# Layer-norm centring, scaling and the second residual add moved from the Vector engine to GpSimd in a hand-synchronised transformer layer

A Trainium2 kernel in raw Bass, reviewed for correctness before it was run.

## The reference

~~~python
import numpy as np
import jax
import jax.numpy as jnp
def _softmax(x, axis=-1):
    return jax.nn.softmax(x, axis=axis)
def _gelu(x):
    return jax.nn.gelu(x, approximate=True)
def _silu(x):
    return jax.nn.silu(x)
def _sigmoid(x):
    return jax.nn.sigmoid(x)
def _layernorm(x, axis=-1, eps=1e-05):
    m = jnp.mean(x, axis=axis, keepdims=True)
    v = jnp.var(x, axis=axis, keepdims=True)
    return (x - m) / jnp.sqrt(v + eps)
def _scatter_add(tgt, idx, src, axis=0):
    return tgt.at[idx].add(src)
def _segment_sum(src, seg, n):
    return jax.ops.segment_sum(src, seg, n)
kernel_name = 'mk_early_fusion_embed_d1_tok_img512_r4_3cd7f2'
def setup_inputs(seed: int=0):
    np.random.seed(seed)
    _w = jnp.asarray
    def _rec_inputs():
        import jax
        import jax.numpy as jnp
        _rk = jax.random.key(seed)
        x = -0.000356955 + 1 * jax.random.normal(jax.random.fold_in(_rk, 1), (8, 3, 224, 224), jnp.float32)
        x_txt = jax.random.randint(jax.random.fold_in(_rk, 51), (8, 512), 0, 12564, jnp.int32)
        return (x, x_txt)
    x, x_txt = _rec_inputs()
    def _L0_tok_setup():
        import jax, jax.numpy as jnp
        import numpy as np
        key = jax.random.key(seed)
        k1, k2, k3 = jax.random.split(key, 3)
        B, C, H, W = (128, 3, 224, 224)
        E, p = (128, 16)
        K = C * p * p
        img = jax.random.normal(k1, (B, C, H, W), dtype=jnp.float32)
        w = jax.random.normal(k2, (E, K), dtype=jnp.float32) * (1.0 / np.sqrt(K))
        b = jax.random.normal(k3, (E,), dtype=jnp.float32)
        return {'img': img, 'w': w, 'b': b, 'patch_size': p}
    _L0_tok_all = _L0_tok_setup()
    _L0_tok_in = {k: v for k, v in _L0_tok_all.items() if k in ('w', 'b')}
    del _L0_tok_all
    def _L0_txt_setup():
        import jax, jax.numpy as jnp
        import numpy as np
        VOCAB = 50257
        D_MODEL = 128
        B, S = (4, 1024)
        key = jax.random.key(seed)
        k_ids, k_w = jax.random.split(key)
        token_ids = jax.random.randint(k_ids, (B, S), 0, VOCAB, dtype=jnp.int64 if jax.config.jax_enable_x64 else jnp.int32)
        w = jax.random.truncated_normal(k_w, -3.0, 3.0, (VOCAB, D_MODEL), dtype=jnp.float32)
        return {'token_ids': token_ids, 'w': w}
    _L0_txt_all = _L0_txt_setup()
    _L0_txt_in = {k: v for k, v in _L0_txt_all.items() if k in ('w',)}
    del _L0_txt_all
    def _L0_attn_setup():
        import jax, jax.numpy as jnp
        import numpy as np
        DIM = 128
        HEADS = 8
        HEAD_DIM = DIM // HEADS
        def sinusoidal_pe(length, d_model):
            pos = jnp.arange(length, dtype=jnp.float32)[:, None]
            div = jnp.exp(jnp.arange(0, d_model, 2, dtype=jnp.float32) * (-jnp.log(jnp.float32(10000.0)) / d_model))
            ang = pos * div
            return jnp.stack([jnp.sin(ang), jnp.cos(ang)], axis=-1).reshape(length, d_model)
        def relative_shift(pos_score):
            B, H, N, M = pos_score.shape
            padded = jnp.pad(pos_score, ((0, 0), (0, 0), (0, 0), (1, 0)))
            padded = padded.reshape(B, H, M + 1, N)
            return padded[:, :, 1:].reshape(B, H, N, M)
        key = jax.random.key(seed)
        ks = jax.random.split(key, 7)
        B, N = (8, 256)
        s = lambda fan: 1.0 / np.sqrt(fan)
        x = jax.random.normal(ks[0], (B, N, DIM), dtype=jnp.float32)
        Wqkv = jax.random.normal(ks[1], (DIM, 3 * DIM), dtype=jnp.float32) * s(DIM)
        Wpos = jax.random.normal(ks[2], (DIM, DIM), dtype=jnp.float32) * s(DIM)
        xav = np.sqrt(6.0 / (HEADS + HEAD_DIM))
        u_bias = jax.random.uniform(ks[3], (HEADS, HEAD_DIM), dtype=jnp.float32, minval=-xav, maxval=xav)
        v_bias = jax.random.uniform(ks[4], (HEADS, HEAD_DIM), dtype=jnp.float32, minval=-xav, maxval=xav)
        Wproj = jax.random.normal(ks[5], (DIM, DIM), dtype=jnp.float32) * s(DIM)
        bproj = jax.random.normal(ks[6], (DIM,), dtype=jnp.float32) * 0.01
        return {'x': x, 'Wqkv': Wqkv, 'Wpos': Wpos, 'u_bias': u_bias, 'v_bias': v_bias, 'Wproj': Wproj, 'bproj': bproj}
    _L0_attn_all = _L0_attn_setup()
    _L0_attn_in = {k: v for k, v in _L0_attn_all.items() if k in ('Wqkv', 'Wpos', 'u_bias', 'v_bias', 'Wproj', 'bproj')}
    del _L0_attn_all
    def _L0_ffn_setup():
        import jax, jax.numpy as jnp
        import numpy as np
        def _haar_dwt2(x):
            a = x[:, ::2, ::2]
            b = x[:, ::2, 1::2]
            c = x[:, 1::2, ::2]
            d = x[:, 1::2, 1::2]
            ll = (a + b + c + d) * 0.5
            lh = (a + b - c - d) * 0.5
            hl = (a - b + c - d) * 0.5
            hh = (a - b - c + d) * 0.5
            return (ll, lh, hl, hh)
        def _haar_idwt2(ll, lh, hl, hh):
            a = (ll + lh + hl + hh) * 0.5
            b = (ll + lh - hl - hh) * 0.5
            c = (ll - lh + hl - hh) * 0.5
            d = (ll - lh - hl + hh) * 0.5
            B, H2, W2 = ll.shape
            out = jnp.zeros((B, 2 * H2, 2 * W2), ll.dtype)
            out = out.at[:, ::2, ::2].set(a)
            out = out.at[:, ::2, 1::2].set(b)
            out = out.at[:, 1::2, ::2].set(c)
            out = out.at[:, 1::2, 1::2].set(d)
            return out
        def _interp_linear_last(x, m):
            n = x.shape[-1]
            pos = jnp.linspace(0.0, 1.0, m, dtype=x.dtype) * (n - 1)
            i0 = jnp.clip(jnp.floor(pos).astype(jnp.int32), 0, n - 2)
            w = pos - i0.astype(x.dtype)
            return x[..., i0] * (1.0 - w) + x[..., i0 + 1] * w
        key = jax.random.key(seed)
        k0, k1, k2 = jax.random.split(key, 3)
        b, f, c, hidden = (128, 64, 128, 512)
        x = jax.random.normal(k0, (b, f, c), dtype=jnp.float32)
        fc1_w = jax.random.normal(k1, (hidden, c), dtype=jnp.float32) * 0.02
        fc1_b = jnp.zeros((hidden,), dtype=jnp.float32)
        fc2_w = jax.random.normal(k2, (c // 2, hidden), dtype=jnp.float32) * 0.02
        fc2_b = jnp.zeros((c // 2,), dtype=jnp.float32)
        return {'x': x, 'fc1_w': fc1_w, 'fc1_b': fc1_b, 'fc2_w': fc2_w, 'fc2_b': fc2_b}
    _L0_ffn_all = _L0_ffn_setup()
    _L0_ffn_in = {k: v for k, v in _L0_ffn_all.items() if k in ('fc1_w', 'fc1_b', 'fc2_w', 'fc2_b')}
    del _L0_ffn_all
    return {'x': x, 'x_txt': x_txt, 'L0_tok_w': _L0_tok_in['w'], 'L0_tok_b': _L0_tok_in['b'], 'L0_txt_w': _L0_txt_in['w'], 'L0_attn_Wqkv': _L0_attn_in['Wqkv'], 'L0_attn_Wpos': _L0_attn_in['Wpos'], 'L0_attn_u_bias': _L0_attn_in['u_bias'], 'L0_attn_v_bias': _L0_attn_in['v_bias'], 'L0_attn_Wproj': _L0_attn_in['Wproj'], 'L0_attn_bproj': _L0_attn_in['bproj'], 'L0_ffn_fc1_w': _L0_ffn_in['fc1_w'], 'L0_ffn_fc1_b': _L0_ffn_in['fc1_b'], 'L0_ffn_fc2_w': _L0_ffn_in['fc2_w'], 'L0_ffn_fc2_b': _L0_ffn_in['fc2_b']}
def reference(x, x_txt, L0_tok_w, L0_tok_b, L0_txt_w, L0_attn_Wqkv, L0_attn_Wpos, L0_attn_u_bias, L0_attn_v_bias, L0_attn_Wproj, L0_attn_bproj, L0_ffn_fc1_w, L0_ffn_fc1_b, L0_ffn_fc2_w, L0_ffn_fc2_b):
    import jax
    import jax.numpy as jnp
    def _L0_tok_ref(img, w, b, patch_size):
        import jax, jax.numpy as jnp
        import numpy as np
        B, C, H, W = img.shape
        p = patch_size
        Hp, Wp = (H // p, W // p)
        S = Hp * Wp
        patches = img.reshape(B, C, Hp, p, Wp, p)
        patches = patches.transpose(0, 2, 4, 1, 3, 5).reshape(B, S, C * p * p)
        out = jnp.einsum('bsk,ek->bse', patches, w) + b
        return out
    def _L0_txt_ref(token_ids, w):
        import jax, jax.numpy as jnp
        import numpy as np
        VOCAB = 50257
        D_MODEL = 128
        B, S = (4, 1024)
        return jnp.take(w, token_ids, axis=0)
    def _L0_attn_ref(x, Wqkv, Wpos, u_bias, v_bias, Wproj, bproj):
        import jax, jax.numpy as jnp
        import numpy as np
        DIM = 128
        HEADS = 8
        HEAD_DIM = DIM // HEADS
        def sinusoidal_pe(length, d_model):
            pos = jnp.arange(length, dtype=jnp.float32)[:, None]
            div = jnp.exp(jnp.arange(0, d_model, 2, dtype=jnp.float32) * (-jnp.log(jnp.float32(10000.0)) / d_model))
            ang = pos * div
            return jnp.stack([jnp.sin(ang), jnp.cos(ang)], axis=-1).reshape(length, d_model)
        def relative_shift(pos_score):
            B, H, N, M = pos_score.shape
            padded = jnp.pad(pos_score, ((0, 0), (0, 0), (0, 0), (1, 0)))
            padded = padded.reshape(B, H, M + 1, N)
            return padded[:, :, 1:].reshape(B, H, N, M)
        B, N, C = x.shape
        scale = HEAD_DIM ** (-0.5)
        qkv = (x @ Wqkv).reshape(B, N, 3, HEADS, HEAD_DIM)
        q = qkv[:, :, 0].transpose(0, 2, 1, 3)
        k = qkv[:, :, 1].transpose(0, 2, 1, 3)
        v = qkv[:, :, 2].transpose(0, 2, 1, 3)
        pe = sinusoidal_pe(N, C)
        p = (pe @ Wpos).reshape(N, HEADS, HEAD_DIM)
        content = jnp.einsum('bhnd,bhmd->bhnm', q + u_bias[None, :, None, :], k)
        pos_score = jnp.einsum('bhnd,mhd->bhnm', q + v_bias[None, :, None, :], p)
        pos_score = relative_shift(pos_score)
        attn = jax.nn.softmax((pos_score + content) * scale, axis=-1)
        out = jnp.einsum('bhnm,bhmd->bhnd', attn, v).transpose(0, 2, 1, 3).reshape(B, N, C)
        return out @ Wproj + bproj
    def _L0_ffn_ref(x, fc1_w, fc1_b, fc2_w, fc2_b):
        import jax, jax.numpy as jnp
        import numpy as np
        def _haar_dwt2(x):
            a = x[:, ::2, ::2]
            b = x[:, ::2, 1::2]
            c = x[:, 1::2, ::2]
            d = x[:, 1::2, 1::2]
            ll = (a + b + c + d) * 0.5
            lh = (a + b - c - d) * 0.5
            hl = (a - b + c - d) * 0.5
            hh = (a - b - c + d) * 0.5
            return (ll, lh, hl, hh)
        def _haar_idwt2(ll, lh, hl, hh):
            a = (ll + lh + hl + hh) * 0.5
            b = (ll + lh - hl - hh) * 0.5
            c = (ll - lh + hl - hh) * 0.5
            d = (ll - lh - hl + hh) * 0.5
            B, H2, W2 = ll.shape
            out = jnp.zeros((B, 2 * H2, 2 * W2), ll.dtype)
            out = out.at[:, ::2, ::2].set(a)
            out = out.at[:, ::2, 1::2].set(b)
            out = out.at[:, 1::2, ::2].set(c)
            out = out.at[:, 1::2, 1::2].set(d)
            return out
        def _interp_linear_last(x, m):
            n = x.shape[-1]
            pos = jnp.linspace(0.0, 1.0, m, dtype=x.dtype) * (n - 1)
            i0 = jnp.clip(jnp.floor(pos).astype(jnp.int32), 0, n - 2)
            w = pos - i0.astype(x.dtype)
            return x[..., i0] * (1.0 - w) + x[..., i0 + 1] * w
        b, f, c = x.shape
        ll, lh, hl, hh = _haar_dwt2(x)
        ll_up = _interp_linear_last(ll, c)
        h = jax.nn.gelu(jnp.einsum('bfc,hc->bfh', ll_up, fc1_w) + fc1_b, approximate=False)
        ll_new = jnp.einsum('bfh,oh->bfo', h, fc2_w) + fc2_b
        return _haar_idwt2(ll_new, lh, hl, hh)
    h = _L0_tok_ref(x, L0_tok_w, L0_tok_b, 16)
    h = jnp.concatenate([h, _L0_txt_ref(x_txt, L0_txt_w)], axis=1)
    h = h + _L0_attn_ref(_layernorm(h, axis=-1), L0_attn_Wqkv, L0_attn_Wpos, L0_attn_u_bias, L0_attn_v_bias, L0_attn_Wproj, L0_attn_bproj)
    h = h + _L0_ffn_ref(_layernorm(h, axis=-1), L0_ffn_fc1_w, L0_ffn_fc1_b, L0_ffn_fc2_w, L0_ffn_fc2_b)
    return h
_drawn_inputs = setup_inputs
def setup_inputs(seed=0):
    import zlib
    import numpy as np
    out = dict(_drawn_inputs(seed))
    spreads = {'L0_ffn_fc1_b': (0.0, 0.8), 'L0_ffn_fc2_b': (0.0, 0.284)}
    factors = {'L0_attn_v_bias': 3.536,
     'L0_attn_bproj': 6.121,
     'L0_ffn_fc1_w': 4.712,
     'L0_ffn_fc2_w': 3.995}
    for name, (base, spread) in spreads.items():
        noise = np.random.default_rng([zlib.crc32(name.encode()), seed]).standard_normal(out[name].shape)
        drawn = base * np.exp(spread * noise) if base else spread * noise
        out[name] = jnp.asarray(drawn.astype(out[name].dtype))
    for name, factor in factors.items():
        out[name] = (out[name] * factor).astype(out[name].dtype)
    return out
~~~

## The kernel before

This version passed the check below.

Parts that the change does not touch are left out, as marked.

~~~python
from contextlib import ExitStack
import concourse.bass as bass
from concourse import mybir
F32 = mybir.dt.float32
BF16 = mybir.dt.bfloat16
I32 = mybir.dt.int32
ALU = mybir.AluOpType
ACT = mybir.ActivationFunctionType
AXIS_X = mybir.AxisListType.X
BATCH = 8
CH = 128
HEADS = 8
DH = CH // HEADS
IMG = 196
TXT = 512
SEQ = IMG + TXT
TILES = 6
TP = SEQ // TILES
HALF = SEQ // 2
KP = 6
HID = 512
LOW = CH // 2
EPS = 1e-5
SCALE = DH**-0.5
GROUP = 4
ROWS = 120
STEPS = 6
SLOTS = 6
Q_RUNS = ((0, 3), (0, 2), (0, 1))
K_RUNS = ((0, 3), (1, 2), (2, 1))
RUNS = len(Q_RUNS)
Q_PLACE = (0, 1, 2)
K_PLACE = (2, 1, 0)
PLACES = (Q_PLACE, K_PLACE)
PACKED = SLOTS * DH
EXTRA = 3
VW = 32
UNITS = HEADS // GROUP
def rows_of(t):
    return min(ROWS, SEQ - t * ROWS)
class Tally:
    def __init__(self, sem, per, before=0):
        self.sem, self.per, self.before, self.n = sem, per, before, 0
    def start(self, it):
        self.base, self.n = it * self.per + self.before, 0
    def inc(self, instruction):
        instruction.then_inc(self.sem, 1)
        self.n += 1
        return self.base + self.n
    def close(self):
        assert self.n == self.per, (self.n, self.per)
def alone(eng):
    eng.nop(nofuse=True)
def tiles3(ap, width):
    return ap[:, :, 0:3 * width].rearrange("p a (b c) -> p a b c", b=3)
def spread(ap, n):
    return ap.unsqueeze(2).broadcast_to([ap.shape[0], ap.shape[1], n])
def spread_to(ap, shape, axis):
    return ap.unsqueeze(axis).broadcast_to(shape)
SIDE = {"emb": 1, "emb_turn": 2, "norm_turn": 2, "proj": 4, "v": 2, "heads": 3, "back": 2, "out": 2,
        "low": 1, "fc1": 4, "fc2": 1}
HALF_TILES = TILES // 2
CHUNKS = HID // 128
LOWS = TILES // 2
SPLITS = (0, 1)
SPLIT_Q, SPLIT_K = SPLITS
SLOTS_U = STEPS * GROUP
SLOTS_B = UNITS * SLOTS_U
HALF_Q = STEPS // 2 * ROWS
STEPS_B = UNITS * STEPS
THIRD = 2 * GROUP
THIRDS_U = SLOTS_U // THIRD
THIRDS_B = UNITS * THIRDS_U
LAG = 2
PV_FROM = 2
COLS = 2 * ROWS
PAIR = 2
RAW_RING = 4
PAIRS_B = SLOTS_B // PAIR
SHIFT_RING = 3
PRESETS = RAW_RING + 2 * UNITS
AT_PROJ = (0, 1, 2, 3)
AT_HEADS = (9, 10, 11)
AT_BACK = (13, 14)
AT_OUT = (16, 17)
AT_LOW = 27
AT_FC1 = (28, 30, 32, 33)
AT_EMB = (34, 35)
AT_EMB_TURN = (36, 37)
AT_FC2 = (38, 39, 40, 41, 42, 43)
AT_V = (44, 45)
AT_NORM_TURN = (46, 47)
AT_FIRST = (2, 5)
AT_REST = (3, 6)
AT_SECOND = (4, 7)
AT_LAST = (5, 8)
AT_FIN_MEAN, AT_FIN_CENTER, AT_FIN_SQUARE, AT_FIN_VAR, AT_FIN_NORM, AT_FIN_LOW = 18, 19, 20, 22, 24, 25
AT_GELU = 34
AT_MEAN, AT_CENTER, AT_SQUARE, AT_VAR, AT_NORM = 38, 39, 40, 41, 44
def count(b, per, n):
    value = b * per + n
    return None if isinstance(value, int) and value <= 0 else value
def exists(b, n=0, per=1):
    return not isinstance(b, int) or 0 <= b * per + n < BATCH * per
def layer(nc, io, out):
    dram = {name: nc.dram_tensor("scratch_" + name, shape, dt, kind="Internal").ap() for name, shape, dt in (
        ("qk", (BATCH, 2, 3, CH, SEQ), BF16),
        ("pos", (3, CH, SEQ), BF16),
        ("bias", (3, HEADS, SEQ), BF16),
        ("raw", (UNITS, GROUP, SEQ * (SEQ + 1)), F32),
    )}
    with ExitStack() as ctx:
        def sb(name, shape, dt=F32):
            return ctx.enter_context(nc.sbuf_tensor("s_" + name, shape, dt))
        def psum(name, shape, dt=F32):
            return ctx.enter_context(nc.psum_tensor(name, shape, dt))
        def sem(name):
            return ctx.enter_context(nc.semaphore(name))
# ... lines 119 to 152 left out
        h, h_next, h_now = (sb(name, [TP, TILES, CH]) for name in ("h", "h_next", "h_now"))
        total, mean, var, rstd = (sb(f"{x}", [TP, TILES]) for x in ("total", "mean", "var", "rstd"))
        normed_all = sb("normed", [128, TILES, CH])
        normed = normed_all[0:TP]
        normed_t = sb("normed_t", [CH, SEQ])
        heads_all = sb("heads", [128, TILES, CH])
        heads = heads_all[0:TP]
        q_x = normed_all[:].rearrange("p j c -> p (j c)")[:, 0:SEQ]
        k_x = heads_all[:].rearrange("p j c -> p (j c)")[:, 0:SEQ]
# ... lines 162 to 166 left out
        v_rows = sb("v_rows", [TP, TILES, CH])
        fin_h = sb("fin_h", [TP, TILES, CH])
        inv = sb("inv", [TP, 4 * GROUP])
        fin_total, fin_mean, fin_var, fin_rstd = (sb(f"fin_{x}", [TP, TILES]) for x in
                                                  ("total", "mean", "var", "rstd"))
        low = sb("low", [TP, LOWS, LOW])
        low_t = sb("low_t", [LOW, LOWS * TP])
# ... lines 174 to 206 left out
        pos_projected, up_done, up_ok = (sem(x) for x in ("pos_projected", "up_done", "up_ok"))
        mean_step, centered_ok, squared, var_ok, rstd_ok, normed_ok = (sem(x) for x in (
            "mean_step", "centered_ok", "squared", "var_ok", "rstd_ok", "normed_ok"))
        h_kept, h_moved = sem("h_kept"), sem("h_moved")
        bias_made, bias_step, bias_parted = sem("bias_made"), sem("bias_step"), sem("bias_parted")
# ... lines 212 to 216 left out
        v_spread = sem("v_spread")
        biased, fin_step, fin_centered, fin_squared, fin_var_ok, fin_rstd_ok, fin_normed = (sem(x) for x in (
            "biased", "fin_step", "fin_centered", "fin_squared", "fin_var_ok", "fin_rstd_ok", "fin_normed"))
        var_step = sem("var_step")
        low_ok, both_ok, activated, result_ok = (sem(x) for x in (
            "low_ok", "both_ok", "activated", "result_ok"))
        def reached(job, b, i=0):
            return count(b, SIDE[job], i + 1)
        block = ctx.enter_context(nc.Block())
        @block.sync
        def _(sp):
            def load_pack(dst, src, runs, heads, at, arrived):
                rows = src.rearrange("s (d h) n -> (s d) h n", h=HEADS)
                s = 0
# ... lines 231 to 234 left out
            def load_q(b, g, half):
                used_by = SLOTS_U * (g - UNITS) + SLOTS_U // 2 * (half + 1)
                if (used := count(b, SLOTS_B, used_by)) is not None:
                    sp.wait_ge(key_scored, used)
                    alone(sp)
# ... lines 240 to 244 left out
            def load_k(b, g):
                if (used := count(b, SLOTS_B, SLOTS_U * (g - 1))) is not None:
                    sp.wait_ge(key_scored, used)
                    alone(sp)
# ... lines 249 to 252 left out
            def load_shifted(b, k):
                g, t = k // STEPS % UNITS, k % STEPS
                if (used := count(b, SLOTS_B, GROUP * (k - SHIFT_RING + 1))) is not None:
                    sp.wait_ge(turned, used)
                alone(sp)
# ... lines 258 to 286 left out
            def batch(b):
                for k in range(STEPS_B):
                    if exists(b, (k + SHIFT_RING - 1) // STEPS, UNITS):
                        load_shifted(b, k + SHIFT_RING - 1)
                    if k == 0 and not (isinstance(b, int) and b == 0):
                        load_q(b, 1, 1)
                    if k == 1:
# ... lines 294 to 302 left out
            batch(0)
            with sp.Fori(1, BATCH - 2) as b:
                batch(b)
            batch(BATCH - 2)
            batch(BATCH - 1)
        @block.gpsimd
        def _(pool):
            def gather(b):
                if (used := reached("emb", b - 1)) is not None:
                    pool.wait_ge(filled["emb"], used)
                alone(pool)
                pool.dma_start(patches[:], io["patches"][b]).then_inc(patches_in, 16)
                if (used := count(b, 16 * TILES, 0)) is not None:
                    pool.wait_ge(gathered, used)
                alone(pool)
                pool.dma_start(index[:], io["index"][b]).then_inc(index_in, 16)
                if (used := count(b, 1, 0)) is not None:
                    pool.wait_ge(centered_ok, used)
                    pool.wait_ge(h_kept, used)
                pool.wait_ge(index_in, count(b, 16, 16))
                alone(pool)
                for j in range(TILES):
                    pool.indirect_dma_start(
                        h[:, j, :], None, io["table"],
                        bass.IndirectOffsetOnAxis(ap=index[:, j:j + 1], axis=0),
                    ).then_inc(gathered, 16)
            def keep_h(b):
                pool.wait_ge(emptied["emb_turn"], reached("emb_turn", b, 1))
                if (used := count(b, 1, 0)) is not None:
                    pool.wait_ge(h_moved, used)
                alone(pool)
                pool.tensor_copy(h_next[:], h[:]).then_inc(h_kept, 1)
            def move_h(b):
                pool.wait_ge(h_kept, count(b, 1, 1))
                if (used := count(b, 1, 0)) is not None:
                    pool.wait_ge(biased, used)
                alone(pool)
# ... lines 340 to 348 left out
            def spread_v(b, g):
                pool.wait_ge(emptied["v"], reached("v", b, 1))
                if (used := count(b, THIRDS_B, THIRDS_U * (g - 1))) is not None:
                    pool.wait_ge(weighed, used)
                alone(pool)
                pool.tensor_copy(v_ones[g][:, :, :, 0:DH],
                                 v_rows[:, :, g * GROUP * DH:(g + 1) * GROUP * DH]
                                 .rearrange("p j (h d) -> p j h d", h=GROUP)).then_inc(v_spread, 1)
            def add_bias(b):
                pool.wait_ge(h_moved, count(b, 1, 1))
                pool.tensor_tensor(fin_h[:], h_now[:], spread_to(b_proj[:], [TP, TILES, CH], 1),
                                   ALU.add).then_inc(biased, 1)
            def store_result(b):
                pool.wait_ge(result_ok, count(b, 1, 1))
                alone(pool)
                pool.dma_start(out[b].rearrange("(p j) c -> p j c", j=TILES), fin_h[:]
                               ).then_inc(result_stored, 16)
                pool.wait_ge(result_stored, count(b, 16, 16))
            def rstd_of_front(b):
                inverse_root(b, var, var_ok, rstd, rstd_ok)
            def rstd_of_finish(b):
                inverse_root(b, fin_var, fin_var_ok, fin_rstd, fin_rstd_ok)
            pool.memset(minus_half[:], -0.5).then_inc(half_set, 1)
            gather(0)
            for i in range(RAW_RING):
                pool.memset(raw[i][:, :, 0:1], 0.0).then_inc(presets, 1)
            for g in range(UNITS):
                pool.memset(v_ones[g][:], 1.0).then_inc(presets, 1)
            pool.wait_ge(third_part, 1)
            pool.dma_start(dram["pos"].rearrange("s c n -> c s n"), parts[1][:]).then_inc(pos_stored, 16)
            keep_h(0)
            pool.wait_ge(half_set, 1)
            rstd_of_front(0)
            gather(1)
            store_parts(0, SPLIT_Q)
            store_parts(0, SPLIT_K)
            spread_v(0, 0)
            rstd_of_front(1)
            pool.wait_ge(finish_consts_in, 16 * 7)
            def batch(b):
                before, next_, after = exists(b - 1), exists(b + 1), exists(b + 2)
                if before:
                    add_bias(b - 1)
                move_h(b)
                if next_:
                    keep_h(b + 1)
                if after:
                    gather(b + 2)
                if next_:
                    store_parts(b + 1, SPLIT_Q)
                spread_v(b, 1)
                if next_:
                    store_parts(b + 1, SPLIT_K)
                if before:
                    rstd_of_finish(b - 1)
                if after:
                    rstd_of_front(b + 2)
                if before:
                    store_result(b - 1)
                if next_:
                    spread_v(b + 1, 0)
            batch(0)
            with pool.Fori(1, BATCH - 2) as b:
                batch(b)
            batch(BATCH - 2)
            batch(BATCH - 1)
            add_bias(BATCH - 1)
            rstd_of_finish(BATCH - 1)
            store_result(BATCH - 1)
        @block.tensor
        def _(pe):
            side = {"emptied": None}
            def fill(job, b, i=0):
                if side["emptied"] is not None:
                    pe.wait_ge(*side["emptied"])
                side["emptied"] = (emptied[job], reached(job, b, i))
            def embed(b, half):
                if half == 0:
                    fill("emb", b)
                    pe.wait_ge(patches_in, count(b, 16, 16))
# ... lines 429 to 442 left out
            def turn_normed(b, a):
                fill("norm_turn", b, a)
                pe.wait_ge(normed_ok, count(b, 1, 1))
                for i in range(3):
                    last = pe.transpose(three(TP)[:, i, :], normed[:, 3 * a + i, :], ident[0:TP, 0:TP])
                last.then_inc(filled["norm_turn"], 1)
            def project(b, i):
# ... lines 450 to 461 left out
            def turn_heads(b, c):
                fill("heads", b, c)
                pe.wait_ge(out_read, count(b, THIRDS_B, THIRDS_B))
                for i in range(2):
                    for g in range(UNITS):
                        at = (i * UNITS + g) * 128
                        last = pe.transpose(ps_side[0:TP, at:at + 128], out_t[g][:, 2 * c + i:SEQ:TILES], ident[:])
                last.then_inc(filled["heads"], 1)
            def turn_back(b, a):
                fill("back", b, a)
                pe.wait_ge(emptied["heads"], reached("heads", b, 2))
                for i in range(3):
                    last = pe.transpose(three(TP)[:, i, :], heads[:, 3 * a + i, :], ident[0:TP, 0:TP])
                last.then_inc(filled["back"], 1)
            def project_out(b, a):
# ... lines 477 to 482 left out
            def turn_low(b):
                fill("low", b)
                pe.wait_ge(low_ok, count(b, 1, 1))
                alone(pe)
                for s in range(LOWS):
# ... lines 488 to 504 left out
            def score_positions(b, n):
                g, t, hh = n // SLOTS_U % UNITS, n // GROUP % STEPS, n % GROUP
                if t in (0, STEPS // 2) and hh == 0:
                    pe.wait_ge(q_in[g][t // (STEPS // 2)], count(b, 16 * RUNS, 16 * RUNS * (n // SLOTS_B + 1)))
                if (used := count(b, SLOTS_B, n)) is not None:
                    pe.wait_ge(pos_read, used)
                rows = rows_of(t)
# ... lines 512 to 515 left out
            def score_keys(b, n):
                g, t, hh = n // SLOTS_U, n // GROUP % STEPS, n % GROUP
                if t == 0 and hh == 0:
                    pe.wait_ge(k_in[g], count(b, 16 * RUNS, 16 * RUNS))
                if (used := count(b, SLOTS_B, n)) is not None:
                    pe.wait_ge(summed, used)
                rows = rows_of(t)
# ... lines 523 to 526 left out
            def turn(b, n):
                t, hh = n // GROUP % STEPS, n % GROUP
                rows = rows_of(t)
                pe.wait_ge(lowered, count(b, SLOTS_B, n + 1))
                if (used := count(b, SLOTS_B, n)) is not None:
                    pe.wait_ge(expd, used)
                for j in range(TILES):
# ... lines 534 to 537 left out
            def weigh(b, m, j):
                u = m // THIRDS_U
                cols_ = rows_of(m * 2 % STEPS) + rows_of(m * 2 % STEPS + 1)
                if j == 0:
                    pe.wait_ge(expd, count(b, SLOTS_B, THIRD * (m + 1)))
                    if (used := count(b, THIRDS_B, m)) is not None:
                        pe.wait_ge(out_read, used)
                    pe.wait_ge(v_spread, count(b, UNITS, u + 1))
# ... lines 546 to 643 left out
        def _(act):
# ... lines 645 to 650 left out
            def square(b):
                act.wait_ge(centered_ok, count(b, 1, 1))
                act.activation(squares, normed, ACT.Square).then_inc(squared, 1)
            def take_normed(b, a):
                act.wait_ge(filled["norm_turn"], reached("norm_turn", b, a))
# ... lines 656 to 688 left out
            def fin_square(b):
                act.wait_ge(fin_centered, count(b, 1, 1))
                if exists(b + 2):
                    act.wait_ge(rest_ok, count(b, 2, 1 + 5))
                act.activation(normed, heads, ACT.Square).then_inc(fin_squared, 1)
            def take_low(b):
                act.wait_ge(filled["low"], reached("low", b))
# ... lines 696 to 699 left out
            def read_positions(b, n):
                w, t, hh = n // PAIR, n // GROUP % STEPS, n % PAIR
                if hh == 0:
                    if (used := count(b, 16 * PAIRS_B // RAW_RING, 16 * (w // RAW_RING))) is not None:
                        act.wait_ge(raw_stored[w % RAW_RING], used)
                act.wait_ge(pos_scored, count(b, SLOTS_B, n + 1))
# ... lines 706 to 715 left out
            def exponentials(b, n):
# ... lines 717 to 719 left out
                if n % THIRD == 0:
                    if (used := count(b, THIRDS_B, m - 1)) is not None:
                        act.wait_ge(weighed, used)
                at = t % 2 * ROWS
                act.activation(probs_t[m % 2][0:TP, hh, :, at:at + rows].rearrange("p (a b) n -> p a b n", a=2),
                               tiles3(ps_turn, ROWS)[0:TP, :, :, 0:rows], ACT.Exp, scale=SCALE).then_inc(expd, 1)
            def read_out(b, m):
# ... lines 727 to 729 left out
                if k == 0:
                    if (used := count(b, 3, 3 * (m // THIRDS_B))) is not None:
                        act.wait_ge(filled["heads"], used)
                act.activation(out_t[g][:, k * ROWS:k * ROWS + cols_], ps_out[:, 0:cols_],
                               ACT.Copy).then_inc(out_read, 1)
# ... lines 735 to 739 left out
            def side_jobs(b, n):
                before, next_, after = exists(b - 1), exists(b + 1), exists(b + 2)
                if next_ and n in AT_PROJ:
                    take_projection(b + 1, AT_PROJ.index(n))
                if next_ and n in AT_FIRST:
                    first(b + 1, AT_FIRST.index(n))
                if next_ and n in AT_SECOND:
                    second(b + 1, AT_SECOND.index(n))
                if before and n in AT_BACK:
                    take_back(b - 1, AT_BACK.index(n))
                if next_ and n in AT_V:
                    take_v(b + 1, AT_V.index(n))
                if after and n == AT_EMB[-1]:
                    bias_embedding(b + 2)
                if before and n == AT_FIN_SQUARE:
                    fin_square(b - 1)
                if before and n == AT_LOW:
                    take_low(b - 1)
                if after and n == AT_SQUARE:
                    square(b + 2)
                if before and n == AT_GELU:
                    gelu(b - 1)
                if after and n in AT_NORM_TURN:
                    take_normed(b + 2, AT_NORM_TURN.index(n))
            def batch(b):
# ... lines 765 to 809 left out
            batch(0)
            with act.Fori(1, BATCH - 2) as b:
                batch(b)
            batch(BATCH - 2)
            batch(BATCH - 1)
            last_b = BATCH - 1
            for n in range(SLOTS_B, SLOTS_B + THIRD + 1):
                tail(last_b, n)
            for a in range(2):
                take_back(last_b, a)
            fin_square(last_b)
            take_low(last_b)
            gelu(last_b)
        @block.vector
        def _(dve):
            means = Tally(mean_step, 2)
            fin = Tally(fin_step, 8)
            def place_embedding(b, a):
                dve.wait_ge(gathered, count(b, 16 * TILES, 16 * TILES))
                dve.wait_ge(filled["emb_turn"], reached("emb_turn", b, a))
                whole = IMG // TILES
                if a == 0:
                    last = dve.tensor_copy(h[0:whole + 1, 0:3, :], three(CH)[0:whole + 1])
                else:
                    dve.tensor_copy(h[0:whole, 3:6, :], three(CH)[0:whole])
                    rest_tiles = IMG % TILES - 3
                    last = dve.tensor_copy(h[whole:whole + 1, 3:3 + rest_tiles, :],
                                           three(CH)[whole:whole + 1, 0:rest_tiles])
                last.then_inc(emptied["emb_turn"], 1)
            def means_of(b):
                means.start(b)
                dve.wait_ge(emptied["emb_turn"], reached("emb_turn", b, 1))
                m = means.inc(dve.reduce_sum(total[:], h[:], AXIS_X))
                dve.wait_ge(mean_step, m)
                means.inc(dve.tensor_scalar(mean[:], total[:], 1.0 / CH, None, ALU.mult))
                means.close()
            def center(b):
                dve.wait_ge(mean_step, count(b, 2, 2))
                dve.tensor_tensor(normed, h[:], spread(mean[:], CH), ALU.subtract).then_inc(centered_ok, 1)
            def variance(b):
                dve.wait_ge(squared, count(b, 1, 1))
                dve.reduce_sum(total[:], squares, AXIS_X).then_inc(var_step, 1)
                dve.wait_ge(var_step, count(b, 1, 1))
                dve.tensor_scalar(var[:], total[:], 1.0 / CH, EPS, ALU.mult, ALU.add).then_inc(var_ok, 1)
            def normalize(b):
                dve.wait_ge(rstd_ok, count(b, 1, 1))
                dve.tensor_tensor(normed, normed, spread(rstd[:], CH), ALU.mult).then_inc(normed_ok, 1)
            def take_rest(b, t):
                dve.wait_ge(first_part, count(b, 2, 1 + t + 1))
                dve.wait_ge(third_part, count(b, 2, 1 + t))
                if t == SPLIT_K:
                    ins = dve.tensor_tensor(rest, k_x, parts[t][:, PLACES[t][0], :], ALU.subtract)
                else:
                    ins = dve.scalar_tensor_tensor(out=rest, in0=q_x, scalar=cols[:, 1:2], in1=parts[t][:, PLACES[t][0], :],
                                                   op0=ALU.add, op1=ALU.subtract)
                ins.then_inc(rest_ok, 1)
            def third(b, t):
                dve.wait_ge(second_part, count(b, 2, 1 + t + 1))
                dve.tensor_tensor(parts[t][:, PLACES[t][2], :], rest, parts[t][:, PLACES[t][1], :], ALU.subtract
                                  ).then_inc(third_part, 1)
            def divide_heads(b, c):
                if c == 0:
                    fin.start(b)
                    if exists(b + 2):
                        dve.wait_ge(rest_ok, count(b, 2, 1 + 6))
                dve.wait_ge(filled["heads"], reached("heads", b, c))
                src = ps_side[0:TP].rearrange("p (x w) -> p x w", w=VW)
                m = fin.inc(dve.reciprocal(inv[:], src[:, :, DH]))
                dve.wait_ge(fin_step, m)
                dve.tensor_tensor(heads[:, 2 * c:2 * c + 2, :].rearrange("p j (x d) -> p (j x) d", d=DH),
                                  src[:, :, 0:DH], spread(inv[:], DH), ALU.mult).then_inc(emptied["heads"], 1)
            def add_projection(b, a):
                dve.wait_ge(biased, count(b, 1, 1))
                dve.wait_ge(filled["out"], reached("out", b, a))
                dve.tensor_tensor(fin_h[:, 3 * a:3 * a + 3, :], fin_h[:, 3 * a:3 * a + 3, :],
                                  three(CH)[0:TP], ALU.add).then_inc(emptied["out"], 1)
            def fin_means(b):
                dve.wait_ge(emptied["out"], reached("out", b, 1))
                m = fin.inc(dve.reduce_sum(fin_total[:], fin_h[:], AXIS_X))
                dve.wait_ge(fin_step, m)
                fin.inc(dve.tensor_scalar(fin_mean[:], fin_total[:], 1.0 / CH, None, ALU.mult))
            def fin_center(b):
                dve.wait_ge(fin_step, count(b, fin.per, 5))
                dve.tensor_tensor(heads, fin_h[:], spread(fin_mean[:], CH), ALU.subtract
                                  ).then_inc(fin_centered, 1)
            def fin_variance(b):
                dve.wait_ge(fin_squared, count(b, 1, 1))
                m = fin.inc(dve.reduce_sum(fin_total[:], normed, AXIS_X))
                dve.wait_ge(fin_step, m)
                dve.tensor_scalar(fin_var[:], fin_total[:], 1.0 / CH, EPS, ALU.mult, ALU.add
                                  ).then_inc(fin_var_ok, 1)
            def fin_normalize(b):
                dve.wait_ge(fin_rstd_ok, count(b, 1, 1))
                dve.tensor_tensor(normed, heads, spread(fin_rstd[:], CH), ALU.mult).then_inc(fin_normed, 1)
            def low_band(b):
                dve.wait_ge(fin_normed, count(b, 1, 1))
                y = normed.rearrange("p (s r) c -> p s r c", r=2)
                m = fin.inc(dve.tensor_tensor(pairs, y[:, :, 0, :], y[:, :, 1, :], ALU.add))
                dve.tensor_tensor(fin_h[:], fin_h[:], normed, ALU.add).then_inc(both_ok, 1)
                dve.wait_ge(fin_step, m)
                z = pairs.rearrange("p s (c e) -> p s c e", e=2)
                dve.tensor_tensor(low[:], z[:, :, :, 0], z[:, :, :, 1], ALU.add).then_inc(low_ok, 1)
            def take_fc1(b, c):
                dve.wait_ge(filled["fc1"], reached("fc1", b, c))
                dve.tensor_scalar(hidden[:, c, :], ps_side[:, 0:LOWS * TP], fc1_b[:, c:c + 1], None,
                                  ALU.add).then_inc(emptied["fc1"], 1)
            def result(b):
                dve.wait_ge(filled["fc2"], reached("fc2", b))
                dve.tensor_tensor(delta[:], ps_side[0:TP, 0:LOWS * LOW].rearrange("p (s c) -> p s c", s=LOWS),
                                  spread_to(fc2_b[:], [TP, LOWS, LOW], 1), ALU.add).then_inc(emptied["fc2"], 1)
                dve.wait_ge(emptied["fc2"], reached("fc2", b))
                dve.wait_ge(low_ok, count(b, 1, 1))
                m = fin.inc(dve.scalar_tensor_tensor(out=delta[:], in0=low[:], scalar=-0.5, in1=delta[:],
                                                     op0=ALU.mult, op1=ALU.add))
                dve.wait_ge(fin_step, m)
                dve.wait_ge(both_ok, count(b, 1, 1))
                for r in range(2):
                    quads = fin_h[:].rearrange("p (s r) c -> p s r c", r=2)[:, :, r, :].rearrange(
                        "p s (c e) -> p s c e", e=2)
                    change = delta[:].unsqueeze(3).broadcast_to([TP, LOWS, LOW, 2])
                    last = dve.scalar_tensor_tensor(out=quads, in0=change, scalar=0.5, in1=quads,
                                                    op0=ALU.mult, op1=ALU.add)
                last.then_inc(result_ok, 1)
                fin.close()
            def sum_and_lower(b, n):
                k, t, hh = n // GROUP, n // GROUP % STEPS, n % GROUP
# ... lines 936 to 942 left out
                dve.tensor_tensor_reduce(out=both, in0=ps_key[0:rows, :, 0:HALF], in1=both, scale=1.0,
                                         scalar=-3.0e38, op0=ALU.add, op1=ALU.max,
                                         accum_out=top[0:rows, hh:hh + 1]).then_inc(summed, 1)
                dve.wait_ge(summed, count(b, SLOTS_B, n + 1))
                dve.tensor_scalar(tile[0:rows, hh, :], tile[0:rows, hh, :], top[0:rows, hh:hh + 1], None,
                                  ALU.subtract).then_inc(lowered, 1)
            def side_jobs(b, n):
                before, next_, after = exists(b - 1), exists(b + 1), exists(b + 2)
                if next_ and n in AT_REST:
                    take_rest(b + 1, AT_REST.index(n))
                if next_ and n in AT_LAST:
                    third(b + 1, AT_LAST.index(n))
                if before and n in AT_HEADS:
                    divide_heads(b - 1, AT_HEADS.index(n))
                if before and n in AT_OUT:
                    add_projection(b - 1, AT_OUT.index(n))
                if before and n == AT_FIN_MEAN:
                    fin_means(b - 1)
                if before and n == AT_FIN_CENTER:
                    fin_center(b - 1)
                if before and n == AT_FIN_VAR:
                    fin_variance(b - 1)
                if after and n in AT_EMB_TURN:
                    place_embedding(b + 2, AT_EMB_TURN.index(n))
                if before and n == AT_FIN_NORM:
                    fin_normalize(b - 1)
                if before and n == AT_FIN_LOW:
                    low_band(b - 1)
                if after and n == AT_MEAN:
                    means_of(b + 2)
                if before and n in AT_FC1:
                    take_fc1(b - 1, AT_FC1.index(n))
                if after and n == AT_CENTER:
                    center(b + 2)
                if after and n == AT_VAR:
                    variance(b + 2)
                if after and n == AT_NORM:
                    normalize(b + 2)
                if before and n == AT_FC2[-1]:
                    result(b - 1)
            def batch(b):
                for n in range(SLOTS_B):
                    sum_and_lower(b, n)
                    side_jobs(b, n)
            dve.wait_ge(consts_in, 16 * 8)
            dve.tensor_tensor(v_less_u, v_heads, u_heads, ALU.subtract).then_inc(no_bias, 1)
            dve.wait_ge(first_part, 1)
            dve.tensor_tensor(pos_rest, rest, parts[1][:, K_PLACE[0], :], ALU.subtract).then_inc(rest_ok, 1)
            dve.wait_ge(second_part, 1)
            dve.tensor_tensor(parts[1][:, K_PLACE[2], :], pos_rest, parts[1][:, K_PLACE[1], :], ALU.subtract
                              ).then_inc(third_part, 1)
            for a in range(2):
                place_embedding(0, a)
            means_of(0)
            center(0)
            variance(0)
            dve.wait_ge(bias_parted, 1)
            b = dve.tensor_tensor(bias_rest, bias_x, bias_parts[:, 0, :], ALU.subtract)
            b.then_inc(bias_step, 1)
            dve.wait_ge(bias_step, 1)
            dve.tensor_copy(bias_parts[:, 1, :], bias_rest).then_inc(bias_step, 1)
            dve.wait_ge(bias_step, 2)
            dve.tensor_tensor(bias_parts[:, 2, :], bias_rest, bias_parts[:, 1, :], ALU.subtract
                              ).then_inc(bias_parted, 1)
            normalize(0)
            for g in range(UNITS):
                dve.memset(q_pack[g][PACKED:PACKED + EXTRA], 1.0).then_inc(presets, 1)
            for t in SPLITS:
                take_rest(0, t)
                third(0, t)
            for a in range(2):
                place_embedding(1, a)
            means_of(1)
            center(1)
            variance(1)
            normalize(1)
            batch(0)
            with dve.Fori(1, BATCH - 2) as b:
                batch(b)
            batch(BATCH - 2)
            batch(BATCH - 1)
            last_b = BATCH - 1
            for c in range(3):
                divide_heads(last_b, c)
            for a in range(2):
                add_projection(last_b, a)
            fin_means(last_b)
            fin_center(last_b)
            fin_variance(last_b)
            fin_normalize(last_b)
            low_band(last_b)
            for c in range(CHUNKS):
                take_fc1(last_b, c)
            result(last_b)
def position_table(np):
    pos = np.arange(SEQ, dtype=np.float32)[:, None]
    div = np.exp(np.arange(0, CH, 2, dtype=np.float32) * (-np.log(np.float32(10000.0)) / np.float32(CH)))
    ang = pos * div
    return np.stack([np.sin(ang), np.cos(ang)], axis=-1).reshape(SEQ, CH).T
def interpolation(np):
    pos = np.linspace(0.0, 1.0, CH, dtype=np.float32) * np.float32(LOW - 1)
    i0 = np.clip(np.floor(pos).astype(np.int32), 0, LOW - 2)
# ... lines 1045 to 1057 left out
def kernel(**inputs):
# ... lines 1059 to 1062 left out
    side = 14
    px = x.reshape(BATCH, 3, side, 16, side, 16).transpose(0, 1, 3, 5, 2, 4)
    patches = px.reshape(BATCH, KP, 128, IMG).transpose(0, 2, 1, 3)
    w_qkv = np.asarray(inputs["L0_attn_Wqkv"])
    index = np.zeros((BATCH, SEQ), np.int32)
    index[:, IMG:] = np.asarray(inputs["x_txt"])
    arrays = {
        "patches": patches,
        "index": index.reshape(BATCH, TP, TILES),
        "table": np.asarray(inputs["L0_txt_w"]),
        "tok_w": np.asarray(inputs["L0_tok_w"]).T.reshape(KP, 128, CH).transpose(1, 0, 2),
# ... lines 1074 to 1092 left out
    io = {name: nc.dram_tensor(name, a.shape, mybir.dt.from_np(a.dtype), kind="ExternalInput").ap()
          for name, a in arrays.items()}
    out = nc.dram_tensor("out", (BATCH, SEQ, CH), F32, kind="ExternalOutput").ap()
# ... lines 1096 to 1098 left out
~~~

## The change

The change takes work off the Vector engine, which carries the per-slot score reduction. Both layer norms' mean subtraction and rstd multiplication, and the addition of the normalised rows into `fin_h`, now run on GpSimd beside the inverse roots already there. The existing semaphores keep their meaning, with a different engine raising them. `center` gains a wait on `low_ok`, because the Vector engine still reads `normed` in `low_band`.

~~~diff
--- before.py
+++ after.py
@@ -77,8 +77,9 @@
 PAIR = 2
 RAW_RING = 4
 PAIRS_B = SLOTS_B // PAIR
 SHIFT_RING = 3
+FIN_STEPS = 8
 PRESETS = RAW_RING + 2 * UNITS
 AT_PROJ = (0, 1, 2, 3)
 AT_HEADS = (9, 10, 11)
 AT_BACK = (13, 14)
@@ -93,11 +94,11 @@
 AT_FIRST = (2, 5)
 AT_REST = (3, 6)
 AT_SECOND = (4, 7)
 AT_LAST = (5, 8)
-AT_FIN_MEAN, AT_FIN_CENTER, AT_FIN_SQUARE, AT_FIN_VAR, AT_FIN_NORM, AT_FIN_LOW = 18, 19, 20, 22, 24, 25
+AT_FIN_MEAN, AT_FIN_SQUARE, AT_FIN_VAR, AT_FIN_LOW = 18, 20, 22, 25
 AT_GELU = 34
-AT_MEAN, AT_CENTER, AT_SQUARE, AT_VAR, AT_NORM = 38, 39, 40, 41, 44
+AT_MEAN, AT_SQUARE, AT_VAR = 38, 40, 42
 def count(b, per, n):
     value = b * per + n
     return None if isinstance(value, int) and value <= 0 else value
 def exists(b, n=0, per=1):
@@ -363,28 +364,45 @@
                 alone(pool)
                 pool.dma_start(out[b].rearrange("(p j) c -> p j c", j=TILES), fin_h[:]
                                ).then_inc(result_stored, 16)
                 pool.wait_ge(result_stored, count(b, 16, 16))
-            def rstd_of_front(b):
+            def center(b):
+                pool.wait_ge(mean_step, count(b, 2, 2))
+                if (used := count(b, 1, -2)) is not None:
+                    pool.wait_ge(low_ok, used)
+                pool.tensor_tensor(normed, h[:], spread(mean[:], CH), ALU.subtract).then_inc(centered_ok, 1)
+            def normalize(b):
                 inverse_root(b, var, var_ok, rstd, rstd_ok)
-            def rstd_of_finish(b):
+                pool.wait_ge(rstd_ok, count(b, 1, 1))
+                pool.tensor_tensor(normed, normed, spread(rstd[:], CH), ALU.mult).then_inc(normed_ok, 1)
+            def fin_center(b):
+                pool.wait_ge(fin_step, count(b, FIN_STEPS, 5))
+                pool.tensor_tensor(heads, fin_h[:], spread(fin_mean[:], CH), ALU.subtract
+                                   ).then_inc(fin_centered, 1)
+            def fin_normalize(b):
                 inverse_root(b, fin_var, fin_var_ok, fin_rstd, fin_rstd_ok)
+                pool.wait_ge(fin_rstd_ok, count(b, 1, 1))
+                pool.tensor_tensor(normed, heads, spread(fin_rstd[:], CH), ALU.mult).then_inc(fin_normed, 1)
+                pool.wait_ge(fin_normed, count(b, 1, 1))
+                pool.tensor_tensor(fin_h[:], fin_h[:], normed, ALU.add).then_inc(both_ok, 1)
             pool.memset(minus_half[:], -0.5).then_inc(half_set, 1)
             gather(0)
             for i in range(RAW_RING):
                 pool.memset(raw[i][:, :, 0:1], 0.0).then_inc(presets, 1)
             for g in range(UNITS):
                 pool.memset(v_ones[g][:], 1.0).then_inc(presets, 1)
             pool.wait_ge(third_part, 1)
             pool.dma_start(dram["pos"].rearrange("s c n -> c s n"), parts[1][:]).then_inc(pos_stored, 16)
+            center(0)
             keep_h(0)
             pool.wait_ge(half_set, 1)
-            rstd_of_front(0)
+            normalize(0)
             gather(1)
             store_parts(0, SPLIT_Q)
             store_parts(0, SPLIT_K)
             spread_v(0, 0)
-            rstd_of_front(1)
+            center(1)
+            normalize(1)
             pool.wait_ge(finish_consts_in, 16 * 7)
             def batch(b):
                 before, next_, after = exists(b - 1), exists(b + 1), exists(b + 2)
                 if before:
@@ -399,11 +417,13 @@
                 spread_v(b, 1)
                 if next_:
                     store_parts(b + 1, SPLIT_K)
                 if before:
-                    rstd_of_finish(b - 1)
+                    fin_center(b - 1)
+                    fin_normalize(b - 1)
                 if after:
-                    rstd_of_front(b + 2)
+                    center(b + 2)
+                    normalize(b + 2)
                 if before:
                     store_result(b - 1)
                 if next_:
                     spread_v(b + 1, 0)
@@ -412,9 +432,10 @@
                 batch(b)
             batch(BATCH - 2)
             batch(BATCH - 1)
             add_bias(BATCH - 1)
-            rstd_of_finish(BATCH - 1)
+            fin_center(BATCH - 1)
+            fin_normalize(BATCH - 1)
             store_result(BATCH - 1)
         @block.tensor
         def _(pe):
             side = {"emptied": None}
@@ -822,9 +843,9 @@
             gelu(last_b)
         @block.vector
         def _(dve):
             means = Tally(mean_step, 2)
-            fin = Tally(fin_step, 8)
+            fin = Tally(fin_step, FIN_STEPS)
             def place_embedding(b, a):
                 dve.wait_ge(gathered, count(b, 16 * TILES, 16 * TILES))
                 dve.wait_ge(filled["emb_turn"], reached("emb_turn", b, a))
                 whole = IMG // TILES
@@ -842,19 +863,13 @@
                 m = means.inc(dve.reduce_sum(total[:], h[:], AXIS_X))
                 dve.wait_ge(mean_step, m)
                 means.inc(dve.tensor_scalar(mean[:], total[:], 1.0 / CH, None, ALU.mult))
                 means.close()
-            def center(b):
-                dve.wait_ge(mean_step, count(b, 2, 2))
-                dve.tensor_tensor(normed, h[:], spread(mean[:], CH), ALU.subtract).then_inc(centered_ok, 1)
             def variance(b):
                 dve.wait_ge(squared, count(b, 1, 1))
                 dve.reduce_sum(total[:], squares, AXIS_X).then_inc(var_step, 1)
                 dve.wait_ge(var_step, count(b, 1, 1))
                 dve.tensor_scalar(var[:], total[:], 1.0 / CH, EPS, ALU.mult, ALU.add).then_inc(var_ok, 1)
-            def normalize(b):
-                dve.wait_ge(rstd_ok, count(b, 1, 1))
-                dve.tensor_tensor(normed, normed, spread(rstd[:], CH), ALU.mult).then_inc(normed_ok, 1)
             def take_rest(b, t):
                 dve.wait_ge(first_part, count(b, 2, 1 + t + 1))
                 dve.wait_ge(third_part, count(b, 2, 1 + t))
                 if t == SPLIT_K:
@@ -887,26 +902,18 @@
                 dve.wait_ge(emptied["out"], reached("out", b, 1))
                 m = fin.inc(dve.reduce_sum(fin_total[:], fin_h[:], AXIS_X))
                 dve.wait_ge(fin_step, m)
                 fin.inc(dve.tensor_scalar(fin_mean[:], fin_total[:], 1.0 / CH, None, ALU.mult))
-            def fin_center(b):
-                dve.wait_ge(fin_step, count(b, fin.per, 5))
-                dve.tensor_tensor(heads, fin_h[:], spread(fin_mean[:], CH), ALU.subtract
-                                  ).then_inc(fin_centered, 1)
             def fin_variance(b):
                 dve.wait_ge(fin_squared, count(b, 1, 1))
                 m = fin.inc(dve.reduce_sum(fin_total[:], normed, AXIS_X))
                 dve.wait_ge(fin_step, m)
                 dve.tensor_scalar(fin_var[:], fin_total[:], 1.0 / CH, EPS, ALU.mult, ALU.add
                                   ).then_inc(fin_var_ok, 1)
-            def fin_normalize(b):
-                dve.wait_ge(fin_rstd_ok, count(b, 1, 1))
-                dve.tensor_tensor(normed, heads, spread(fin_rstd[:], CH), ALU.mult).then_inc(fin_normed, 1)
             def low_band(b):
                 dve.wait_ge(fin_normed, count(b, 1, 1))
                 y = normed.rearrange("p (s r) c -> p s r c", r=2)
                 m = fin.inc(dve.tensor_tensor(pairs, y[:, :, 0, :], y[:, :, 1, :], ALU.add))
-                dve.tensor_tensor(fin_h[:], fin_h[:], normed, ALU.add).then_inc(both_ok, 1)
                 dve.wait_ge(fin_step, m)
                 z = pairs.rearrange("p s (c e) -> p s c e", e=2)
                 dve.tensor_tensor(low[:], z[:, :, :, 0], z[:, :, :, 1], ALU.add).then_inc(low_ok, 1)
             def take_fc1(b, c):
@@ -957,28 +964,20 @@
                 if before and n in AT_OUT:
                     add_projection(b - 1, AT_OUT.index(n))
                 if before and n == AT_FIN_MEAN:
                     fin_means(b - 1)
-                if before and n == AT_FIN_CENTER:
-                    fin_center(b - 1)
                 if before and n == AT_FIN_VAR:
                     fin_variance(b - 1)
                 if after and n in AT_EMB_TURN:
                     place_embedding(b + 2, AT_EMB_TURN.index(n))
-                if before and n == AT_FIN_NORM:
-                    fin_normalize(b - 1)
                 if before and n == AT_FIN_LOW:
                     low_band(b - 1)
                 if after and n == AT_MEAN:
                     means_of(b + 2)
                 if before and n in AT_FC1:
                     take_fc1(b - 1, AT_FC1.index(n))
-                if after and n == AT_CENTER:
-                    center(b + 2)
                 if after and n == AT_VAR:
                     variance(b + 2)
-                if after and n == AT_NORM:
-                    normalize(b + 2)
                 if before and n == AT_FC2[-1]:
                     result(b - 1)
             def batch(b):
                 for n in range(SLOTS_B):
@@ -993,9 +992,8 @@
                               ).then_inc(third_part, 1)
             for a in range(2):
                 place_embedding(0, a)
             means_of(0)
-            center(0)
             variance(0)
             dve.wait_ge(bias_parted, 1)
             b = dve.tensor_tensor(bias_rest, bias_x, bias_parts[:, 0, :], ALU.subtract)
             b.then_inc(bias_step, 1)
@@ -1003,20 +1001,17 @@
             dve.tensor_copy(bias_parts[:, 1, :], bias_rest).then_inc(bias_step, 1)
             dve.wait_ge(bias_step, 2)
             dve.tensor_tensor(bias_parts[:, 2, :], bias_rest, bias_parts[:, 1, :], ALU.subtract
                               ).then_inc(bias_parted, 1)
-            normalize(0)
             for g in range(UNITS):
                 dve.memset(q_pack[g][PACKED:PACKED + EXTRA], 1.0).then_inc(presets, 1)
             for t in SPLITS:
                 take_rest(0, t)
                 third(0, t)
             for a in range(2):
                 place_embedding(1, a)
             means_of(1)
-            center(1)
             variance(1)
-            normalize(1)
             batch(0)
             with dve.Fori(1, BATCH - 2) as b:
                 batch(b)
             batch(BATCH - 2)
@@ -1026,11 +1021,9 @@
                 divide_heads(last_b, c)
             for a in range(2):
                 add_projection(last_b, a)
             fin_means(last_b)
-            fin_center(last_b)
             fin_variance(last_b)
-            fin_normalize(last_b)
             low_band(last_b)
             for c in range(CHUNKS):
                 take_fc1(last_b, c)
             result(last_b)
~~~

## The check

The check is the build for the chip, then a run in the instruction-level simulator with its race detector on. The run must end, and the outputs must be finite and agree with the reference within bounds. The ways it can end:

A. it passes
B. a data race: two accesses to the same memory (SBUF, PSUM or DRAM) that nothing orders, a PSUM bank conflict among them
C. a semaphore race: a wait that different increments can meet, or an increment or clear that is not ordered with a wait and can change what the wait sees
D. deadlock or hang: instructions wait on each other for ever, whether the build finds the cycle, the simulator stops, or the run times out
E. NaN or inf turns up in an output or on the way
F. wrong values: finite, but they differ from the reference by more than the check allows
G. a read of memory that was never written or still holds another tile's data, or an access out of bounds
H. the build refuses the kernel: no space, an operand or instruction that the hardware rules do not allow, or a check of the builder such as low-precision accumulation
I. the chip stops the program with an error

## The review, before the run

**`normed`.** In batch b the order is: ACT `fin_square(b-1)` writes it, DVE `fin_variance` reads it, Pool `fin_normalize` rewrites it, DVE `low_band` and Pool's residual add read it, then Pool `center(b+2)` overwrites it.
- DVE waits for its own reduction before raising `fin_var_ok`, and `inverse_root` presumably waits on that, so the Pool rewrite is ordered.
- `low_band` waits `fin_normed`. `center(b+2)` waits `low_ok >= (b+2)-2 = b`, which is exactly `low_band(b-1)`. The pair sum that reads `normed` is waited for before `low_ok` rises.
- For b = 0 and the two prologue calls, `count(b, 1, -2)` is None, and there is no earlier `low_band`.
- Pool's `fin_h[:], fin_h[:], normed` read is followed by Pool's `center` write with no wait on `both_ok`. DVE waits `both_ok` only at slot 43, while `mean_step` comes at slot 38, so no chain closes this. It is a write after a read on one engine over the same partitions. The Trainium skill's "GPSIMD Engine Reference" gives each core its own 16 partitions and lets a core start the next instruction only after its share of the last, so the data are safe. A detector that demands a wait even here would object. The author does place such self-waits in `keep_h`, `move_h` and `take_rest`.

**`heads`.** `fin_center` waits `fin_step` at 8b+5: three reciprocals plus two mean steps. That follows `add_projection`, hence the PE reads in `turn_back`. `fin_normalize` reads `heads` after the chain `fin_centered`, `fin_squared`, `fin_var_ok`.

**`fin_h`.** The Pool add comes after `fin_step` 5 and before DVE `result`, which waits `both_ok`. `store_result` waits `result_ok`, and the next `add_bias` follows the finished store.

**`mean`, `total`, `var`, `rstd`.** DVE rewrites `mean` only after `variance` of the previous batch waited `squared`, which follows `centered_ok`. DVE no longer waits `rstd_ok`, but `normed_ok` leads through projection and `first_part` to `take_rest`, before the next `means_of`. The next write of `rstd` lies behind that same chain.

**`h`.** `gather` still waits `centered_ok` and `h_kept`. `center` gets `gathered` and `emb_turn` through `mean_step`.

**Counts.** `fin` is still 3+2+1+1+1 = 8; the moved add never used the tally. `centered_ok`, `normed_ok`, `fin_centered`, `fin_normed` and `both_ok` each rise once per batch, from one engine.

**Progress.** Pool batch b waits on DVE slots 5 and 8, then 18, 22, 38, 25, 42, 43, and then on V at 45. That order rises except for 25, which DVE has passed by 38, and `center(b+2)` precedes `spread_v(b+1, 0)`, so ACT's square at 40 does not wait on its own V job at 44. The last two batches and the epilogue match.

In the prologue `center(1)` now stands behind `spread_v(0, 0)`. This hangs only if ACT squares batch 1 before `take_v(0)`. That order is not shown; the DVE and Pool prologues suggest V of batch 0 comes first.

**Prologue overlap.** `normalize(0)` used to follow the DVE bias split; now `normed_ok(0)` can rise before it. If `bias_x` or `bias_rest` is a view of `heads_all`, ACT's batch-0 projection could overwrite it early. Their definitions are hidden. They cannot alias `normed`, which was live across the split before. `center(0)` follows `third_part`, so `pos_rest` is done by then.

**Operands.** All moved operands are SBUF fp32 on 118 partitions from partition 0, so the "PSUM" page's ban on GpSimd is respected. Pool already ran `tensor_tensor` with a broadcast input in `add_bias`. The arithmetic and its order are unchanged, and no visible code still uses the removed `AT_*` names.

**Least trusted place:** the prologue, where hidden aliases and ACT order matter, followed by the unwaited Pool overwrite of `normed`.

A 62%, B 22%, C 2%, D 8%, E 1%, F 2%, G 1%, H 2%, I 0%

Forecast: A

## The result

The version failed with a data race.

~~~text
RaceCondition: Single-core race (core 0)
WRITE(s_normed) without proper synchronization with prior op READ(s_normed) which is Pool instruction #74, but this WRITE is only synchronized with Pool instructions through #73.
Prior Instruction I-1110 :  PL TensorTensor wait:S[fin_normed]>=R[Pool_Pool___fori_1006_i_snap_1009] out=[dt.float32@s_fin_h_set:[[768, 118], [1, 768]]] in=[dt.float32@s_fin_h_set:[[768, 118], [1, 768]], dt.float32@s_normed_set:[[768, 118], [1, 768]]] op=AluOpType.add  update:S[both_ok]++1
Current Instruction I-1117 :  PL TensorTensor wait:S[low_ok]>=R[Pool_Pool___fori_1006_i_snap_1009] out=[dt.float32@s_normed_set:[[768, 118], [1, 768]]] in=[dt.float32@s_h_set:[[768, 118], [1, 768]], dt.float32@s_mean_set:[[6, 118], [1, 6], [0, 128]]] op=AluOpType.subtract  update:S[centered_ok]++1
~~~

## The repair

A later version passed the same check. Against the failing version:

~~~diff
--- before.py
+++ after.py
@@ -363,18 +363,19 @@
                 pool.wait_ge(result_ok, count(b, 1, 1))
                 alone(pool)
                 pool.dma_start(out[b].rearrange("(p j) c -> p j c", j=TILES), fin_h[:]
                                ).then_inc(result_stored, 16)
                 pool.wait_ge(result_stored, count(b, 16, 16))
             def center(b):
                 pool.wait_ge(mean_step, count(b, 2, 2))
                 if (used := count(b, 1, -2)) is not None:
                     pool.wait_ge(low_ok, used)
+                    pool.wait_ge(both_ok, used)
                 pool.tensor_tensor(normed, h[:], spread(mean[:], CH), ALU.subtract).then_inc(centered_ok, 1)
             def normalize(b):
                 inverse_root(b, var, var_ok, rstd, rstd_ok)
                 pool.wait_ge(rstd_ok, count(b, 1, 1))
                 pool.tensor_tensor(normed, normed, spread(rstd[:], CH), ALU.mult).then_inc(normed_ok, 1)
             def fin_center(b):
                 pool.wait_ge(fin_step, count(b, FIN_STEPS, 5))
                 pool.tensor_tensor(heads, fin_h[:], spread(fin_mean[:], CH), ALU.subtract
                                    ).then_inc(fin_centered, 1)
~~~

## Why

**The two accesses.** Both are on Pool, and inside a batch they sit almost next to each other. `fin_normalize(b - 1)` ends with `pool.tensor_tensor(fin_h[:], fin_h[:], normed, ALU.add).then_inc(both_ok, 1)`, which reads `normed`. The next Pool work, when `after` holds, is `center(b + 2)`, whose `pool.tensor_tensor(normed, h[:], spread(mean[:], CH), ALU.subtract)` overwrites `normed`. The message names this pair. The prior instruction is the add with `update:S[both_ok]++1`. The current one is the subtract with `update:S[centered_ok]++1`.

**What orders them.** `center(b + 2)` has two waits.
- `low_ok`: `count(b, 1, -2)` taken at b+2 gives b, and `low_band(b - 1)` raises `low_ok` to b. `low_band` waits `fin_normed` and nothing later from Pool. So `low_ok` proves that Pool finished the multiply that raises `fin_normed`, which is the compute instruction just before the add.
- `mean_step`: `means_of(b + 2)` runs at slot 38. The Vector engine first waits for this batch's `both_ok` in `result(b - 1)`, at slot 43. So `mean_step` brings no knowledge of the add either.

This matches the numbers in the message. The add is `Pool instruction #74`, and the write is `only synchronized with Pool instructions through #73`. Reading #73 as the `fin_normed` multiply is an inference, because left-out lines prevent counting Pool instructions.

`batch(0)` has no `before`, so the pair first exists in the `Fori` trip with b = 1. The registers in the message belong to that loop. The message does not print the trip.

**Why the earlier version was clean.** The add and `center` were both on the Vector engine. The add ran at slot 25 and `center` at slot 39. Between them that engine waited on semaphores raised by its own later instructions, for example `dve.wait_ge(summed, count(b, SLOTS_B, n + 1))` in every slot, and `mean_step` itself was raised by it. Those waits covered the older read without naming it. On Pool nothing but waits stands between the two instructions, and none of them goes past the multiply. The new `low_ok` wait covers the Vector engine's read that stayed in `low_band`. The other read of `normed` in the old `low_band`, the add that moved to Pool, got no wait.

**The repair.** It is one line, `pool.wait_ge(both_ok, used)`, under the same condition. `used` is b, and `both_ok` reaches b when the add of `fin_normalize(b - 1)` completes, since only that add raises it, once per batch. The wait therefore orders the write after the exact read in the message. It is a real completion wait and not a switch that silences the check. It cannot block for ever, because the add stands before `center` in Pool's program and its own wait is on the earlier multiply. For `center(0)`, `center(1)` and `center(2)` `count` returns None, and no earlier add exists. The existing `low_ok` wait still names the Vector engine's read, which the `mean_step` wait covers too, since `means_of(b + 2)` follows `low_band(b - 1)` and its wait for the pair sum.

**What stays open.** The failing run stopped at this pair. That no other race lay behind it follows only from the later version passing the same check.

## On a chip

Probably only the checker objects. By the Trainium skill's "GPSIMD Engine Reference" each core owns 16 partitions and starts the next Pool instruction after finishing its own share of the last, and both instructions cover the same 118 rows of `s_normed`, so no core overwrites rows another still reads. The page states no write-after-read guarantee for this case, and no chip run is shown.

## The review in hindsight

The review found the very pair and showed that nothing orders it: "DVE waits `both_ok` only at slot 43, while `mean_step` comes at slot 38, so no chain closes this." It then chose A at 62% with B at 22%.

The step that went wrong is forecasting a pass from "so the data are safe". That answers what the cores would do. The check was a simulator run with a race detector, and whether that detector lets same-engine program order stand in for a semaphore was left as a condition: "A detector that demands a wait even here would object."

The code pointed to the answer. Except in its first call, `take_rest` waits for a `third_part` raised by the Vector engine's own earlier `third`, before overwriting `rest`, which that instruction read. This is the same write-after-read shape on one engine, in a version that had passed. The review cited `take_rest` as such a self-wait and did not let it decide.

Its concerns about the prologue, named as the least trusted place, did not come up in either run.

## What to carry to other kernels

When instructions move to another engine under hand-written semaphores, list every reader of each buffer again and check what proves to the next writer that each read has completed. A move can drop an order that the old engine's unrelated self-waits supplied. In this run the check did not accept program order on Pool for a read followed by an overwrite. A wait on another engine's semaphore covers the first engine's own work only as far as that other engine had itself waited for it, directly or through further engines.
